# Second gather buffer so that tile 1's embedding rows are fetched early, with layer-1 chunks redistributed between the transposes

A Trainium2 kernel in raw Bass, reviewed for correctness before it was run.

## The reference

~~~python
import numpy as np
import jax
import jax.numpy as jnp
def _softmax(x, axis=-1):
    return jax.nn.softmax(x, axis=axis)
def _gelu(x):
    return jax.nn.gelu(x, approximate=True)
def _silu(x):
    return jax.nn.silu(x)
def _sigmoid(x):
    return jax.nn.sigmoid(x)
def _layernorm(x, axis=-1, eps=1e-05):
    m = jnp.mean(x, axis=axis, keepdims=True)
    v = jnp.var(x, axis=axis, keepdims=True)
    return (x - m) / jnp.sqrt(v + eps)
def _scatter_add(tgt, idx, src, axis=0):
    return tgt.at[idx].add(src)
def _segment_sum(src, seg, n):
    return jax.ops.segment_sum(src, seg, n)
kernel_name = 'mk_dlrm_tower_d1_rec_r8_202139'
def setup_inputs(seed: int=0):
    np.random.seed(seed)
    _w = jnp.asarray
    def _rec_inputs():
        import jax
        import jax.numpy as jnp
        _tk = jax.random.key(seed)
        ids = jnp.stack([jax.random.randint(jax.random.fold_in(_tk, 200 + f), (512,), 0, v, jnp.int32) for f, v in enumerate([1250, 125000, 1000, 1000, 1250, 1000, 1250, 12500, 1000, 1250, 1250, 12500, 12500, 1000, 1000, 12500, 1250, 1000, 1250, 1000, 12500, 1250, 1250, 1250, 12500, 1250])], axis=1)
        tbl_0 = 0.05 * jax.random.normal(jax.random.fold_in(_tk, 500 + 0), (1250, 128), jnp.float32)
        tbl_1 = 0.05 * jax.random.normal(jax.random.fold_in(_tk, 500 + 1), (125000, 128), jnp.float32)
        tbl_2 = 0.05 * jax.random.normal(jax.random.fold_in(_tk, 500 + 2), (1000, 128), jnp.float32)
        tbl_3 = 0.05 * jax.random.normal(jax.random.fold_in(_tk, 500 + 3), (1000, 128), jnp.float32)
        tbl_4 = 0.05 * jax.random.normal(jax.random.fold_in(_tk, 500 + 4), (1250, 128), jnp.float32)
        tbl_5 = 0.05 * jax.random.normal(jax.random.fold_in(_tk, 500 + 5), (1000, 128), jnp.float32)
        tbl_6 = 0.05 * jax.random.normal(jax.random.fold_in(_tk, 500 + 6), (1250, 128), jnp.float32)
        tbl_7 = 0.05 * jax.random.normal(jax.random.fold_in(_tk, 500 + 7), (12500, 128), jnp.float32)
        tbl_8 = 0.05 * jax.random.normal(jax.random.fold_in(_tk, 500 + 8), (1000, 128), jnp.float32)
        tbl_9 = 0.05 * jax.random.normal(jax.random.fold_in(_tk, 500 + 9), (1250, 128), jnp.float32)
        tbl_10 = 0.05 * jax.random.normal(jax.random.fold_in(_tk, 500 + 10), (1250, 128), jnp.float32)
        tbl_11 = 0.05 * jax.random.normal(jax.random.fold_in(_tk, 500 + 11), (12500, 128), jnp.float32)
        tbl_12 = 0.05 * jax.random.normal(jax.random.fold_in(_tk, 500 + 12), (12500, 128), jnp.float32)
        tbl_13 = 0.05 * jax.random.normal(jax.random.fold_in(_tk, 500 + 13), (1000, 128), jnp.float32)
        tbl_14 = 0.05 * jax.random.normal(jax.random.fold_in(_tk, 500 + 14), (1000, 128), jnp.float32)
        tbl_15 = 0.05 * jax.random.normal(jax.random.fold_in(_tk, 500 + 15), (12500, 128), jnp.float32)
        tbl_16 = 0.05 * jax.random.normal(jax.random.fold_in(_tk, 500 + 16), (1250, 128), jnp.float32)
        tbl_17 = 0.05 * jax.random.normal(jax.random.fold_in(_tk, 500 + 17), (1000, 128), jnp.float32)
        tbl_18 = 0.05 * jax.random.normal(jax.random.fold_in(_tk, 500 + 18), (1250, 128), jnp.float32)
        tbl_19 = 0.05 * jax.random.normal(jax.random.fold_in(_tk, 500 + 19), (1000, 128), jnp.float32)
        tbl_20 = 0.05 * jax.random.normal(jax.random.fold_in(_tk, 500 + 20), (12500, 128), jnp.float32)
        tbl_21 = 0.05 * jax.random.normal(jax.random.fold_in(_tk, 500 + 21), (1250, 128), jnp.float32)
        tbl_22 = 0.05 * jax.random.normal(jax.random.fold_in(_tk, 500 + 22), (1250, 128), jnp.float32)
        tbl_23 = 0.05 * jax.random.normal(jax.random.fold_in(_tk, 500 + 23), (1250, 128), jnp.float32)
        tbl_24 = 0.05 * jax.random.normal(jax.random.fold_in(_tk, 500 + 24), (12500, 128), jnp.float32)
        tbl_25 = 0.05 * jax.random.normal(jax.random.fold_in(_tk, 500 + 25), (1250, 128), jnp.float32)
        _rk = jax.random.fold_in(_tk, 7)
        r_dense_x = -0.000514642 + 1.00011 * jax.random.normal(jax.random.fold_in(_rk, 101), (512, 128), jnp.float32)
        W_top1 = 0.0456912 * jax.random.normal(jax.random.fold_in(_tk, 801), (479, 512), jnp.float32)
        W_top2 = 0.0441942 * jax.random.normal(jax.random.fold_in(_tk, 802), (512, 256), jnp.float32)
        W_top3 = 0.0625 * jax.random.normal(jax.random.fold_in(_tk, 803), (256, 1), jnp.float32)
        b_top1 = jnp.zeros((512,), jnp.float32)
        b_top2 = jnp.zeros((256,), jnp.float32)
        return (r_dense_x, ids, tbl_0, tbl_1, tbl_2, tbl_3, tbl_4, tbl_5, tbl_6, tbl_7, tbl_8, tbl_9, tbl_10, tbl_11, tbl_12, tbl_13, tbl_14, tbl_15, tbl_16, tbl_17, tbl_18, tbl_19, tbl_20, tbl_21, tbl_22, tbl_23, tbl_24, tbl_25, W_top1, b_top1, W_top2, b_top2, W_top3)
    r_dense_x, ids, tbl_0, tbl_1, tbl_2, tbl_3, tbl_4, tbl_5, tbl_6, tbl_7, tbl_8, tbl_9, tbl_10, tbl_11, tbl_12, tbl_13, tbl_14, tbl_15, tbl_16, tbl_17, tbl_18, tbl_19, tbl_20, tbl_21, tbl_22, tbl_23, tbl_24, tbl_25, W_top1, b_top1, W_top2, b_top2, W_top3 = _rec_inputs()
    def _L0_rec_setup():
        import jax, jax.numpy as jnp
        import numpy as np
        F = 26
        D = 128
        B = 2048
        _TRIU_I, _TRIU_J = np.triu_indices(F + 1, k=1)
        _TRIU_I = jnp.asarray(_TRIU_I)
        _TRIU_J = jnp.asarray(_TRIU_J)
        key = jax.random.key(seed)
        k1, k2 = jax.random.split(key)
        sparse_x = jax.random.normal(k1, (B, F, D), dtype=jnp.float32)
        dense_x = jax.random.normal(k2, (B, D), dtype=jnp.float32)
        return {'sparse_x': sparse_x, 'dense_x': dense_x}
    _L0_rec_all = _L0_rec_setup()
    _L0_rec_in = {k: v for k, v in _L0_rec_all.items() if k in ()}
    del _L0_rec_all
    return {'r_dense_x': r_dense_x, 'ids': ids, 'tbl_0': tbl_0, 'tbl_1': tbl_1, 'tbl_2': tbl_2, 'tbl_3': tbl_3, 'tbl_4': tbl_4, 'tbl_5': tbl_5, 'tbl_6': tbl_6, 'tbl_7': tbl_7, 'tbl_8': tbl_8, 'tbl_9': tbl_9, 'tbl_10': tbl_10, 'tbl_11': tbl_11, 'tbl_12': tbl_12, 'tbl_13': tbl_13, 'tbl_14': tbl_14, 'tbl_15': tbl_15, 'tbl_16': tbl_16, 'tbl_17': tbl_17, 'tbl_18': tbl_18, 'tbl_19': tbl_19, 'tbl_20': tbl_20, 'tbl_21': tbl_21, 'tbl_22': tbl_22, 'tbl_23': tbl_23, 'tbl_24': tbl_24, 'tbl_25': tbl_25, 'W_top1': W_top1, 'b_top1': b_top1, 'W_top2': W_top2, 'b_top2': b_top2, 'W_top3': W_top3}
def reference(r_dense_x, ids, tbl_0, tbl_1, tbl_2, tbl_3, tbl_4, tbl_5, tbl_6, tbl_7, tbl_8, tbl_9, tbl_10, tbl_11, tbl_12, tbl_13, tbl_14, tbl_15, tbl_16, tbl_17, tbl_18, tbl_19, tbl_20, tbl_21, tbl_22, tbl_23, tbl_24, tbl_25, W_top1, b_top1, W_top2, b_top2, W_top3):
    import jax
    import jax.numpy as jnp
    def _L0_rec_ref(sparse_x, dense_x):
        import jax, jax.numpy as jnp
        import numpy as np
        F = 26
        D = 128
        B = 2048
        _TRIU_I, _TRIU_J = np.triu_indices(F + 1, k=1)
        _TRIU_I = jnp.asarray(_TRIU_I)
        _TRIU_J = jnp.asarray(_TRIU_J)
        combined = jnp.concatenate([sparse_x, dense_x[:, None, :]], axis=1)
        interact = jnp.einsum('bfd,bgd->bfg', combined, combined)
        return interact[:, _TRIU_I, _TRIU_J]
    e = jnp.stack([tbl_0[ids[:, 0]], tbl_1[ids[:, 1]], tbl_2[ids[:, 2]], tbl_3[ids[:, 3]], tbl_4[ids[:, 4]], tbl_5[ids[:, 5]], tbl_6[ids[:, 6]], tbl_7[ids[:, 7]], tbl_8[ids[:, 8]], tbl_9[ids[:, 9]], tbl_10[ids[:, 10]], tbl_11[ids[:, 11]], tbl_12[ids[:, 12]], tbl_13[ids[:, 13]], tbl_14[ids[:, 14]], tbl_15[ids[:, 15]], tbl_16[ids[:, 16]], tbl_17[ids[:, 17]], tbl_18[ids[:, 18]], tbl_19[ids[:, 19]], tbl_20[ids[:, 20]], tbl_21[ids[:, 21]], tbl_22[ids[:, 22]], tbl_23[ids[:, 23]], tbl_24[ids[:, 24]], tbl_25[ids[:, 25]]], axis=1)
    z = _L0_rec_ref(e, r_dense_x)
    z = z.reshape(z.shape[0], -1)
    h = jnp.concatenate([z, r_dense_x], axis=1)
    h = jnp.maximum(h @ W_top1 + b_top1, 0.0)
    h = jnp.maximum(h @ W_top2 + b_top2, 0.0)
    y = h @ W_top3
    return y
_drawn_inputs = setup_inputs
def setup_inputs(seed=0):
    import zlib
    import numpy as np
    out = dict(_drawn_inputs(seed))
    spreads = {'b_top1': (0.0, 0.1), 'b_top2': (0.0, 0.1)}
    factors = {}
    for name, (base, spread) in spreads.items():
        noise = np.random.default_rng([zlib.crc32(name.encode()), seed]).standard_normal(out[name].shape)
        drawn = base * np.exp(spread * noise) if base else spread * noise
        out[name] = jnp.asarray(drawn.astype(out[name].dtype))
    for name, factor in factors.items():
        out[name] = (out[name] * factor).astype(out[name].dtype)
    return out
~~~

## The kernel before

This version passed the check below.

~~~python
import concourse.bass as bass
from concourse import mybir
from contextlib import ExitStack
ALU = mybir.AluOpType
ACT = mybir.ActivationFunctionType
F32 = mybir.dt.float32
F32R = mybir.dt.float32r
I32 = mybir.dt.int32
U32 = mybir.dt.uint32
P = 128
BANK = 512
NF = 26
NV = NF + 1
HALF = NV // 2
SLOT = 32
SLOTS = P // SLOT
GT = 4
SHARED = SLOTS - 1
ALONE = NV - 2 * SHARED * GT
TG = 4
QB = 16
WARM = 23
EARLY = 8
LATE = 2
def feature_order(n_rows):
    by_size = sorted(range(NF), key=lambda f: n_rows[f])
    early, late = by_size[:EARLY], by_size[EARLY:EARLY + LATE]
    gathered = [f for f in range(NF) if f not in early + late]
    return gathered, late, early
def lower_column(r, g):
    return 1 + SHARED * g + r if r < SHARED else HALF * g
def has_upper(r, c, a):
    return r < SHARED and (a < c or a > c + HALF)
def dlrm_tower(nc, xT, ids, ids_rows, tables, upper, w1, w1x, b1, w2, b2, w3, out):
    B = ids.shape[0]
    D = xT.shape[0]
    N1, N2 = w2.shape
    C1, C2 = N1 // P, N2 // P
    NT = B // P
    QN = P // SLOTS
    QH = QN // QB
    gathered_f, late_f, early_f = feature_order([a.shape[0] for a in tables])
    GF = gathered_f + late_f
    PF = early_f + late_f
    NPF = len(PF)
    NG = len(gathered_f)
    entry = [LATE + i for i in range(EARLY)] + list(range(LATE))
    DENSE = NPF
    def groups(n):
        return [range(a, min(a + TG, n)) for a in range(0, n, TG)]
    GROUPS_0, GROUPS = groups(NG + LATE), groups(NG)
    LAST = len(GROUPS) - 1
    AFTER_PICK = {EARLY - 1 - len(GROUPS_0) + k: k for k in range(len(GROUPS_0))}
    L1_AFTER = {1: (0,), 2:(1,2), LAST: (3,), }
    assert C1 == 4 and C2 == 2
    W_AFTER = EARLY - 1
    AHEAD = 4
    KP = 125
    PLACES = [tables[f].shape[0] // KP for f in PF]
    R_MAX = max(PLACES)
    assert all(KP * r == tables[f].shape[0] for r, f in zip(PLACES, PF))
    assert len(set(PLACES[:EARLY])) == 1 and len(set(PLACES[EARLY:])) <= 1
    HOTS = [sum(r - 1 for r in PLACES[:i]) for i in range(NPF)]
    assert D == P and QB * NV <= BANK and B <= BANK
    ctx = ExitStack()
    with ctx:
        def sb(name, shape, dt=F32):
            return ctx.enter_context(nc.sbuf_tensor(name, shape, dt))
        def pb(name, shape):
            return ctx.enter_context(nc.psum_tensor(name, shape, F32))
        def sem(name):
            return ctx.enter_context(nc.semaphore(name))
        ident = sb("ident", [P, P])
        row_id = [sb(f"row_id{s}", [KP, R_MAX], I32) for s in range(2)]
        minus_row = [sb(f"minus_row{s}", [KP, 1]) for s in range(2)]
        apart = sb("apart", [KP, 2, B])
        idx = sb("idx", [P, NT, NF], I32)
        picks = sb("picks", [KP, NPF, B], I32)
        tbl = sb("tbl", [KP, AHEAD, R_MAX, D])
        tbl_hi = sb("tbl_hi", [KP, 2, R_MAX, D], F32R)
        tbl_lo = sb("tbl_lo", [KP, 2, R_MAX, D], F32R)
        hot = [sb(f"hot{i}", [KP, R_MAX, B], F32R) for i in range(2)]
        px = sb("px", [D, NPF + 1, B])
        w1_sb = sb("w1_sb", [P, GT, N1])
        w1x_sb = sb("w1x_sb", [D, N1])
        w2_sb = sb("w2_sb", [P, C1, N2])
        w3_sb = sb("w3_sb", [P, C2])
        b1_sb = sb("b1_sb", [P, C1])
        b2_sb = sb("b2_sb", [P, C2])
        rows = sb("rows", [P, NG + LATE, D])
        upper_sb = sb("upper_sb", [P, GT], I32)
        vT = sb("vT", [D, P, NV])
        z_sb = sb("z_sb", [P, GT, P])
        h1_sb = sb("h1_sb", [P, C1, P])
        h2_sb = sb("h2_sb", [P, C2, P])
        y_sb = sb("y_sb", [P, NT])
        tr_ps = [pb(f"tr_ps{i}", [P, TG, P]) for i in range(2)]
        z_ps = pb("z_ps", [P, QH, BANK])
        h1_ps = [pb(f"h1_ps{s}", [P, BANK]) for s in range(2)]
        h2_ps = [pb(f"h2_ps{m}", [P, BANK]) for m in range(C2)]
        y_ps = h2_ps[0][:, P:P + 1]
        ids_loaded = sem("ids_loaded")
        picks_loaded = [sem(f"picks_loaded{i}") for i in range(NPF)]
        tbl_loaded = [sem(f"tbl_loaded{i}") for i in range(NPF)]
        w_loaded = sem("w_loaded")
        x_loaded = sem("x_loaded")
        ident_zero = sem("ident_zero")
        ident_made = sem("ident_made")
        row_id_made = sem("row_id_made")
        z_cleared = sem("z_cleared")
        hi_made = sem("hi_made")
        lo_made = sem("lo_made")
        minus_row_made = sem("minus_row_made")
        hot_made = sem("hot_made")
        apart_made = sem("apart_made")
        last_hot_made = sem("last_hot_made")
        picked = sem("picked")
        pick_kept = sem("pick_kept")
        gathered = [sem(f"gathered{k}") for k in range(len(GROUPS_0))]
        transposed = [sem(f"transposed{k}") for k in range(len(GROUPS_0))]
        vt_copied = [sem(f"vt_copied{k}") for k in range(len(GROUPS_0))]
        px_placed = sem("px_placed")
        z_made = [sem(f"z_made{h}") for h in range(QH)]
        lower_moved = [[sem(f"lower_moved{h}_{j}") for j in range(SLOTS)] for h in range(QH)]
        z_moved = sem("z_moved")
        h1_made = [sem(f"h1_made{c}") for c in range(C1)]
        h1_kept = [sem(f"h1_kept{c}") for c in range(C1)]
        h2_made = [sem(f"h2_made{m}") for m in range(C2)]
        h2_kept = [sem(f"h2_kept{m}") for m in range(C2)]
        y_made = sem("y_made")
        y_kept = sem("y_kept")
        stored = sem("stored")
        N_W = 7
        block = ctx.enter_context(nc.Block())
        def pick_cols(i):
            return slice(0 if i < EARLY else P, B)
        @block.sync
        def _(sp):
            sp.dma_start(idx[:, :, :], ids.rearrange("(p t) f -> p t f", t=NT)).then_inc(ids_loaded, 16)
            for i, f in enumerate(PF):
                sp.dma_start(picks[:, i, :], ids_rows[i:i + 1, :].broadcast_to([KP, B])).then_inc(picks_loaded[i], 16)
                if i >= AHEAD:
                    sp.wait_ge(hi_made, i - AHEAD + 1)
                    sp.wait_ge(lo_made, i - AHEAD + 1)
                sp.dma_start(tbl[:, i % AHEAD, 0:PLACES[i], :], tables[f].rearrange("(p r) d -> p r d", p=KP))\
                    .then_inc(tbl_loaded[i], 16)
            sp.dma_start(px[:, DENSE, :], xT).then_inc(x_loaded, 16)
            sp.wait_ge(hi_made, W_AFTER)
            for dst, src in ((upper_sb, upper), (b1_sb, b1), (b2_sb, b2), (w3_sb, w3), (w1x_sb, w1x), (w1_sb, w1),
                             (w2_sb, w2.rearrange("(c p) n -> p c n", p=P))):
                sp.dma_start(dst[:], src).then_inc(w_loaded, 16)
            sp.wait_ge(y_kept, NT)
            sp.dma_start(out.rearrange("(p t) o -> p (t o)", t=NT), y_sb[:, :]).then_inc(stored, 16)
            sp.wait_ge(stored, 16)
        @block.gpsimd
        def _(pool):
            for s in range(2):
                pool.iota(row_id[s][:, :], [[1, R_MAX]], base=0, channel_multiplier=PLACES[-s]).then_inc(row_id_made, 1)
            pool.wait_ge(ident_zero, 1)
            pool.affine_select(out=ident[:, :], in_=ident[:, :], compare_op=ALU.not_equal, fill=1.0,
                               base=0, pattern=[[-1, P]], channel_multiplier=1).then_inc(ident_made, 1)
            pool.wait_ge(ids_loaded, 16)
            for t in range(NT):
                for k, group in enumerate(GROUPS if t else GROUPS_0):
                    if t:
                        pool.wait_ge(transposed[k], t)
                    for u in group:
                        pool.indirect_dma_start(
                            rows[:, u, :], None, tables[GF[u]],
                            bass.IndirectOffsetOnAxis(idx[:, t, GF[u]:GF[u] + 1].bitcast(U32), 0),
                        ).then_inc(gathered[k], 16)
        @block.tensor
        def _(pe):
            def pick(i):
                R, cols = PLACES[i], pick_cols(i)
                acc = h1_ps[i % 2][:, cols]
                if i >= 2:
                    pe.wait_ge(pick_kept, i - 1)
                pe.wait_ge(hi_made, i + 1)
                for r in range(R):
                    if r < R - 1:
                        pe.wait_ge(hot_made, HOTS[i] + r + 1)
                    else:
                        pe.wait_ge(last_hot_made, i + 1)
                    nc.tensor.matmul(acc, tbl_hi[:, i % 2, r, :], hot[i % 2][:, r, cols], start=(r == 0), stop=False)
                pe.wait_ge(lo_made, i + 1)
                for r in range(R):
                    last = nc.tensor.matmul(acc, tbl_lo[:, i % 2, r, :], hot[i % 2][:, r, cols],
                                            start=False, stop=(r == R - 1))
                last.then_inc(picked, 1)
            def transpose(t, k, of_tile, before):
                pe.wait_ge(gathered[k], 16 * (len(GROUPS_0[k]) + t * len(GROUPS[k])) if before else 16 * len(of_tile[k]))
                if k >= 2:
                    pe.wait_ge(vt_copied[k - 2], t + 1)
                elif before:
                    pe.wait_ge(vt_copied[max(j for j in range(len(before)) if j % 2 == k)], t)
                for i, u in enumerate(of_tile[k]):
                    last = nc.tensor.transpose(tr_ps[k % 2][:, i, :], rows[:, u, :], ident[:, :])
                last.then_inc(transposed[k], 1)
            def interact(t, of_tile):
                for k in range(len(of_tile)):
                    pe.wait_ge(vt_copied[k], t + 1)
                pe.wait_ge(px_placed, t + 1)
                for q in range(QN):
                    for j in range(SLOTS):
                        v = vT[:, QN * j + q, :]
                        c = NV * (q % QB)
                        last = nc.tensor.matmul(z_ps[SLOT * j:SLOT * j + NV, q // QB, c:c + NV], v, v,
                                                start=True, stop=True)
                    if q % QB == QB - 1:
                        last.then_inc(z_made[q // QB], 1)
            def layer1(t, chunks):
                for c in chunks:
                    n = slice(P * c, P * c + P)
                    acc = h1_ps[c % 2][:, P * (c // 2):P * (c // 2) + P]
                    if c >= 2:
                        pe.wait_ge(h1_kept[c - 2], t + 1)
                    nc.tensor.matmul(acc, w1x_sb[:, n], px[:, DENSE, bass.ds(P * t, P)], start=True, stop=False)
                    if c == 0:
                        pe.wait_ge(z_moved, t + 1)
                    for g in range(GT):
                        last = nc.tensor.matmul(acc, w1_sb[:, g, n], z_sb[:, g, :], start=False, stop=(g == GT - 1))
                    last.then_inc(h1_made[c], 1)
            def layer2(t):
                for m in range(C2):
                    for c in range(C1):
                        if m == 0:
                            pe.wait_ge(h1_kept[c], t + 1)
                        last = nc.tensor.matmul(h2_ps[m][:, 0:P], w2_sb[:, c, P * m:P * m + P],
                                                h1_sb[:, c, :], start=(c == 0), stop=(c == C1 - 1))
                    last.then_inc(h2_made[m], 1)
            def layer3(t):
                for m in range(C2):
                    pe.wait_ge(h2_kept[m], t + 1)
                    last = nc.tensor.matmul(y_ps, h2_sb[:, m, :], w3_sb[:, m:m + 1],
                                            start=(m == 0), stop=(m == C2 - 1))
                last.then_inc(y_made, 1)
            pe.wait_ge(ident_made, 1)
            for i in range(WARM):
                nc.tensor.transpose(tr_ps[0][:, i % TG, :], ident[:, :], ident[:, :])
            for i in range(EARLY):
                pick(i)
                if i in AFTER_PICK:
                    transpose(0, AFTER_PICK[i], GROUPS_0, None)
            for k in range(2):
                transpose(1, k, GROUPS, GROUPS_0)
            interact(0, GROUPS_0)
            for i in range(EARLY, NPF):
                pick(i)
            def step(t, first):
                for k in range(len(GROUPS)):
                    if not (first and k < 2):
                        transpose(t, k, GROUPS, GROUPS)
                    if k == 1 and first:
                        pe.wait_ge(w_loaded, 16 * N_W)
                        pe.wait_ge(pick_kept, NPF)
                    elif k == 1:
                        layer3(t - 2)
                    if k in L1_AFTER:
                        layer1(t - 1, L1_AFTER[k])
                interact(t, GROUPS)
                layer2(t - 1)
            step(1, True)
            with pe.Fori(2, NT) as t:
                step(t, False)
            layer1(NT - 1, (0,))
            layer3(NT - 2)
            layer1(NT - 1, (1, 2, 3))
            layer2(NT - 1)
            layer3(NT - 1)
        def copy_group(eng, copy, t, k, of_tile):
            eng.wait_ge(transposed[k], t + 1)
            g = of_tile[k]
            copy(vT[:, :, g[0]:g[-1] + 1].rearrange("d p f -> d f p"), tr_ps[k % 2][:, 0:len(g), :])\
                .then_inc(vt_copied[k], 1)
        def z_part(h, j, r, upper):
            n = GT if r < SHARED else ALONE
            c = lower_column(r, 0) + upper * HALF
            stride = lower_column(r, 1) - lower_column(r, 0)
            src = z_ps[SLOT * j:SLOT * j + NV, h, 0:QB * NV]\
                .rearrange("f (q g) -> f g q", g=NV)[:, c:c + stride * (n - 1) + 1:stride]
            at = QN * j + QB * h
            dst = z_sb[SLOT * r:SLOT * r + NV, 0:n, at:at + QB]
            return dst, src
        @block.vector
        def _(dve):
            copy = nc.vector.tensor_copy
            def keep_h1(t, c):
                dve.wait_ge(h1_made[c], t + 1)
                nc.vector.tensor_scalar(h1_sb[:, c, :], h1_ps[0][:, P * (c // 2):P * (c // 2) + P], b1_sb[:, c:c + 1],
                                        0.0, ALU.add, ALU.max).then_inc(h1_kept[c], 1)
            def place_upper(t):
                for h in range(QH):
                    for j in range(SLOTS):
                        dve.wait_ge(w_loaded, 16 * N_W)
                        dve.wait_ge(lower_moved[h][j], t + 1)
                        for r in range(SHARED):
                            dst, src = z_part(h, j, r, True)
                            mask = upper_sb[SLOT * r:SLOT * r + NV, :].unsqueeze(2).broadcast_to([NV, GT, QB])
                            last = nc.vector.copy_predicated(dst, mask, src)
                last.then_inc(z_moved, 1)
            nc.vector.memset(ident[:, :], 0.0).then_inc(ident_zero, 1)
            nc.vector.memset(z_sb[:, :, :], 0.0).then_inc(z_cleared, 1)
            dve.wait_ge(row_id_made, 2)
            for s in range(2):
                R = PLACES[-s]
                nc.vector.tensor_scalar(minus_row[s][:, :], row_id[s][:, R - 1:R], -1.0, None, ALU.mult)\
                    .then_inc(minus_row_made, 1)
            for i in range(NPF):
                R, cols = PLACES[i], pick_cols(i)
                dve.wait_ge(picks_loaded[i], 16)
                if i >= 2:
                    dve.wait_ge(picked, i - 1)
                for r in range(R - 1):
                    nc.vector.tensor_scalar(hot[i % 2][:, r, cols], picks[:, i, cols], row_id[i >= EARLY][:, r:r + 1], None,
                                            ALU.is_equal).then_inc(hot_made, 1)
                dve.wait_ge(hi_made, i + 1)
                nc.vector.tensor_tensor(tbl_lo[:, i % 2, 0:R, :], tbl[:, i % AHEAD, 0:R, :], tbl_hi[:, i % 2, 0:R, :].bitcast(F32),
                                        ALU.subtract).then_inc(lo_made, 1)
            dve.wait_ge(z_made[QH - 1], 1)
            copy_group(dve, copy, 1, 0, GROUPS)
            place_upper(0)
            def step(t, first):
                if not first:
                    copy_group(dve, copy, t, 0, GROUPS)
                keep_h1(t - 1, 0)
                copy_group(dve, copy, t, 2, GROUPS)
                keep_h1(t - 1, 2)
                for k in range(4, len(GROUPS), 2):
                    copy_group(dve, copy, t, k, GROUPS)
                place_upper(t)
            step(1, True)
            with dve.Fori(2, NT) as t:
                step(t, False)
            for c in (0, 2):
                keep_h1(NT - 1, c)
        @block.scalar
        def _(act):
            def copy(dst, src):
                return nc.scalar.activation(dst, src, ACT.Copy)
            def place_px(t):
                copy(vT[:, :, NG:NV].rearrange("d p f -> d f p"), px[:, :, bass.ds(P * t, P)]).then_inc(px_placed, 1)
            def move_lower(t):
                for h in range(QH):
                    act.wait_ge(z_made[h], t + 1)
                    for j in range(SLOTS):
                        for r in range(SLOTS):
                            dst, src = z_part(h, j, r, False)
                            last = copy(dst, src)
                        last.then_inc(lower_moved[h][j], 1)
            def keep_h1(t, c):
                act.wait_ge(h1_made[c], t + 1)
                nc.scalar.activation(h1_sb[:, c, :], h1_ps[1][:, P * (c // 2):P * (c // 2) + P], ACT.Relu,
                                     bias=b1_sb[:, c:c + 1]).then_inc(h1_kept[c], 1)
            def keep_h2(t):
                for m in range(C2):
                    act.wait_ge(h2_made[m], t + 1)
                    nc.scalar.activation(h2_sb[:, m, :], h2_ps[m][:, 0:P], ACT.Relu,
                                         bias=b2_sb[:, m:m + 1]).then_inc(h2_kept[m], 1)
            def keep_y(t):
                act.wait_ge(y_made, t + 1)
                copy(y_sb[:, bass.ds(t, 1)], y_ps).then_inc(y_kept, 1)
            def keep_pick(i):
                act.wait_ge(picked, i + 1)
                if i < EARLY:
                    first = copy(vT[:, :, NG + entry[i]], h1_ps[i % 2][:, 0:P])
                    if i == EARLY - 1:
                        first.then_inc(px_placed, 1)
                copy(px[:, entry[i], pick_cols(i)], h1_ps[i % 2][:, pick_cols(i)]).then_inc(pick_kept, 1)
                if i in AFTER_PICK:
                    copy_group(act, copy, 0, AFTER_PICK[i], GROUPS_0)
            def prepare_pick(i):
                R, cols, s = PLACES[i], pick_cols(i), int(i >= EARLY)
                act.wait_ge(tbl_loaded[i], 16)
                if i >= 2:
                    act.wait_ge(picked, i - 1)
                copy(tbl_hi[:, i % 2, 0:R, :], tbl[:, i % AHEAD, 0:R, :]).then_inc(hi_made, 1)
                act.wait_ge(picks_loaded[i], 16)
                act.wait_ge(minus_row_made, s + 1)
                nc.scalar.activation(apart[:, i % 2, cols], picks[:, i, cols], ACT.Abs, bias=minus_row[s][:, :])\
                    .then_inc(apart_made, 1)
                act.wait_ge(apart_made, i + 1)
                nc.scalar.activation(hot[i % 2][:, R - 1, cols], apart[:, i % 2, cols], ACT.Relu, bias=1.0, scale=-1.0)\
                    .then_inc(last_hot_made, 1)
            for i in range(EARLY):
                prepare_pick(i)
                if i >= 2:
                    keep_pick(i - 2)
            act.wait_ge(x_loaded, 16)
            copy(vT[:, :, NF], px[:, DENSE, 0:P])
            for i in range(EARLY, NPF):
                keep_pick(i - 2)
                prepare_pick(i)
            for i in range(NPF - 2, EARLY):
                keep_pick(i)
            act.wait_ge(z_cleared, 1)
            move_lower(0)
            for i in range(max(NPF - 2, EARLY), NPF):
                keep_pick(i)
            act.wait_ge(pick_kept, NPF)
            act.wait_ge(w_loaded, 16 * N_W)
            def step(t, layer3_due):
                copy_group(act, copy, t, 1, GROUPS)
                if layer3_due:
                    keep_y(t - 2)
                place_px(t)
                keep_h1(t - 1, 1)
                copy_group(act, copy, t, 3, GROUPS)
                keep_h1(t - 1, 3)
                move_lower(t)
                keep_h2(t - 1)
            step(1, False)
            with act.Fori(2, NT) as t:
                step(t, True)
            keep_y(NT - 2)
            for c in (1, 3):
                keep_h1(NT - 1, c)
            keep_h2(NT - 1)
            keep_y(NT - 1)
def kernel(**inputs):
    import numpy as np
    import concourse.bacc as bacc
    from concourse.bass_utils import run_bass_kernel_spmd
    nc = bacc.Bacc("TRN2", target_bir_lowering=False, num_devices=1)
    arrays = {}
    def dram(name, a):
        arrays[name] = np.ascontiguousarray(a)
        return nc.dram_tensor(name, a.shape, mybir.dt.from_np(a.dtype), kind="ExternalInput").ap()
    x = np.asarray(inputs["r_dense_x"])
    ids = np.asarray(inputs["ids"])
    tables = [np.asarray(inputs[f"tbl_{i}"]) for i in range(NF)]
    W1 = np.asarray(inputs["W_top1"])
    NT = x.shape[0] // P
    gathered, late, early = feature_order([a.shape[0] for a in tables])
    order = gathered + late + early + [NF]
    pair = {fg: n for n, fg in enumerate(zip(*(i.tolist() for i in np.triu_indices(NV, k=1))))}
    w1 = np.zeros((P, GT, W1.shape[1]), W1.dtype)
    upper = np.zeros((P, GT), np.int32)
    left = dict(pair)
    for g in range(GT):
        for r in range(SLOTS if g < ALONE else SHARED):
            for a in range(NV):
                c = lower_column(r, g)
                at = SLOT * r + a, g
                upper[at] = has_upper(r, c, a)
                c += HALF * upper[at]
                n = left.pop((min(order[a], order[c]), max(order[a], order[c])), None)
                if n is not None:
                    w1[at] = W1[n]
    assert not left
    def by_tile(a):
        return a.reshape(a.shape[0], P, NT).transpose(0, 2, 1).reshape(a.shape)
    args = [dram("xT", by_tile(x.T)), dram("ids", ids), dram("ids_rows", by_tile(ids.T[early + late])),
            [dram(f"tbl_{i}", a) for i, a in enumerate(tables)],
            dram("upper", upper), dram("w1", w1), dram("w1x", W1[len(pair):]),
            dram("b1", np.asarray(inputs["b_top1"]).reshape(-1, P).T),
            dram("w2", np.asarray(inputs["W_top2"])),
            dram("b2", np.asarray(inputs["b_top2"]).reshape(-1, P).T),
            dram("w3", np.asarray(inputs["W_top3"]).reshape(-1, P).T)]
    out = nc.dram_tensor("y", (x.shape[0], 1), F32, kind="ExternalOutput").ap()
    dlrm_tower(nc, *args, out)
    return run_bass_kernel_spmd(nc, [arrays], core_ids=[0]).results[0]["y"]
~~~

## The change

The kernel gathers embedding rows for four batch tiles, transposes them, forms pairwise products and runs a three-layer MLP. This version adds a second `rows` buffer so that tile 1's gathers need not wait until tile 0's rows have been transposed. Tile 2 returns to the first buffer and waits only for tile 0's transposes of the same group. Layer-1 chunk 2 also moves from after transpose group 2 to after group 3, so that the last copies overlap more matmul work.

~~~diff
--- before.py
+++ after.py
@@ -50,9 +50,9 @@
         return [range(a, min(a + TG, n)) for a in range(0, n, TG)]
     GROUPS_0, GROUPS = groups(NG + LATE), groups(NG)
     LAST = len(GROUPS) - 1
     AFTER_PICK = {EARLY - 1 - len(GROUPS_0) + k: k for k in range(len(GROUPS_0))}
-    L1_AFTER = {1: (0,), 2:(1,2), LAST: (3,), }
+    L1_AFTER = {1: (0, ), 2:(1,), LAST: (2,3)}
     assert C1 == 4 and C2 == 2
     W_AFTER = EARLY - 1
     AHEAD = 4
     KP = 125
@@ -86,9 +86,9 @@
         w2_sb = sb("w2_sb", [P, C1, N2])
         w3_sb = sb("w3_sb", [P, C2])
         b1_sb = sb("b1_sb", [P, C1])
         b2_sb = sb("b2_sb", [P, C2])
-        rows = sb("rows", [P, NG + LATE, D])
+        rows = [sb(f"rows{s}", [P, NG + LATE, D]) for s in range(2)]
         upper_sb = sb("upper_sb", [P, GT], I32)
         vT = sb("vT", [D, P, NV])
         z_sb = sb("z_sb", [P, GT, P])
         h1_sb = sb("h1_sb", [P, C1, P])
@@ -161,13 +161,13 @@
                                base=0, pattern=[[-1, P]], channel_multiplier=1).then_inc(ident_made, 1)
             pool.wait_ge(ids_loaded, 16)
             for t in range(NT):
                 for k, group in enumerate(GROUPS if t else GROUPS_0):
-                    if t:
-                        pool.wait_ge(transposed[k], t)
+                    if t >= 2:
+                        pool.wait_ge(transposed[k], 1 if t == 2 else t)
                     for u in group:
                         pool.indirect_dma_start(
-                            rows[:, u, :], None, tables[GF[u]],
+                            rows[t == 1][:, u, :], None, tables[GF[u]],
                             bass.IndirectOffsetOnAxis(idx[:, t, GF[u]:GF[u] + 1].bitcast(U32), 0),
                         ).then_inc(gathered[k], 16)
         @block.tensor
         def _(pe):
@@ -187,9 +187,9 @@
                 for r in range(R):
                     last = nc.tensor.matmul(acc, tbl_lo[:, i % 2, r, :], hot[i % 2][:, r, cols],
                                             start=False, stop=(r == R - 1))
                 last.then_inc(picked, 1)
-            def transpose(t, k, of_tile, before):
+            def transpose(t, k, of_tile, before, rows=rows[0]):
                 pe.wait_ge(gathered[k], 16 * (len(GROUPS_0[k]) + t * len(GROUPS[k])) if before else 16 * len(of_tile[k]))
                 if k >= 2:
                     pe.wait_ge(vt_copied[k - 2], t + 1)
                 elif before:
@@ -242,16 +242,16 @@
                 pick(i)
                 if i in AFTER_PICK:
                     transpose(0, AFTER_PICK[i], GROUPS_0, None)
             for k in range(2):
-                transpose(1, k, GROUPS, GROUPS_0)
+                transpose(1, k, GROUPS, GROUPS_0, rows[1])
             interact(0, GROUPS_0)
             for i in range(EARLY, NPF):
                 pick(i)
             def step(t, first):
                 for k in range(len(GROUPS)):
                     if not (first and k < 2):
-                        transpose(t, k, GROUPS, GROUPS)
+                        transpose(t, k, GROUPS, GROUPS, rows[first])
                     if k == 1 and first:
                         pe.wait_ge(w_loaded, 16 * N_W)
                         pe.wait_ge(pick_kept, NPF)
                     elif k == 1:
~~~

## The check

The check is the build for the chip, then a run in the instruction-level simulator with its race detector on. The run must end, and the outputs must be finite and agree with the reference within bounds. The ways it can end:

A. it passes
B. a data race: two accesses to the same memory (SBUF, PSUM or DRAM) that nothing orders, a PSUM bank conflict among them
C. a semaphore race: a wait that different increments can meet, or an increment or clear that is not ordered with a wait and can change what the wait sees
D. deadlock or hang: instructions wait on each other for ever, whether the build finds the cycle, the simulator stops, or the run times out
E. NaN or inf turns up in an output or on the way
F. wrong values: finite, but they differ from the reference by more than the check allows
G. a read of memory that was never written or still holds another tile's data, or an access out of bounds
H. the build refuses the kernel: no space, an operand or instruction that the hardware rules do not allow, or a check of the builder such as low-precision accumulation
I. the chip stops the program with an error

## The review, before the run

**Gather semaphores (least trusted).** Pool issues the gathers, and each ends in `.then_inc(gathered[k], 16)`. The semaphore is chosen by group only, not by tile or buffer. PE waits for `16 * len(of_tile[k])` on tile 0 and for `16 * (len(GROUPS_0[k]) + t * len(GROUPS[k]))` afterwards.

With `NG` = 16 and `LATE` = 2, `GROUPS_0` has sizes 4, 4, 4, 4, 2 and `GROUPS` has 4, 4, 4, 4. For k = 0..3 the PE thresholds are 64, 128, 192 and 256.

Before the change, tile t's gathers waited for `transposed[k] >= t`. PE raises that only after it has passed its gather wait for tile t-1. So at most one tile's increments were outstanding on `gathered[k]`, and each threshold needed every one of them.

Now the guard is `if t >= 2`. Pool issues tile 0's 18 gathers and then tile 1's 16 without a wait. For `gathered[0]`, 64 increments from tile 0 and 64 from tile 1 can be in flight before PE evaluates `>= 64`. For example, 60 from tile 0 and 4 from tile 1 satisfy it while a tile 0 row is still missing.

Issue order on Pool does not close this. The Trainium skill's page "DMA: Bandwidth & Descriptors" says the engines of a transfer finish independently, that sharing a queue does not order completions, and that each in-flight slot needs its own semaphore.

The same hole appears one tile later. Tile 2 waits for `1 if t == 2 else t`, so for `transposed[k] >= 1`, which proves only that tile 0 was transposed. Its 64 increments can then meet PE's tile 1 wait for 128. Tile 3 waits for 3, which follows PE's tile 2 wait, so it is safe. The pick and table loads use one semaphore per transfer (`picks_loaded[i]`, `tbl_loaded[i]`); the gathers do not have that protection.

**Data in `rows`.** The buffers are separated correctly. Tile 1 writes `rows[1]`, and all four of its groups are read from there: k = 0, 1 through the explicit `rows[1]`, k = 2, 3 through `rows[first]` with `first` true. Tiles 2 and 3 use `rows[0]`. Tile 2's overwrite follows tile 0's read through `transposed[k] >= 1`, and tile 3's follows tile 2's through 3. The exposed relation is read-after-gather, because the ambiguous count is its only guard. A premature read would also be a data race, but the ambiguous wait is the more direct report.

**Python scoping.** The default `rows=rows[0]` is evaluated in the enclosing function, where `rows` is the list. `rows[t == 1]` uses a Python integer `t`. Both are safe.

**Layer-1 move.** Chunks 0, 1, 2 and 3 each still run once per step. Chunk 2 waits for `h1_kept[0]`, which DVE raises before copy 2. Transpose 3 needs only `vt_copied[1]` from ACT and the gather. DVE's `keep_h1(t - 1, 2)` waits for a PE chunk that no longer precedes transpose 3, but nothing in that transpose needs it. No cycle forms.

**PSUM.** Chunks 0 and 2 share `h1_ps[0]`, and chunks 1 and 3 share `h1_ps[1]`. The `h1_kept[c - 2]` waits still keep PE off a bank being read. `layer2` waits for all four chunks before the next tile. The alternation of `tr_ps` is unchanged.

**z_sb and h1_sb.** Moving chunk 2 keeps it before `interact(t)`, so `z_made` still follows the last read of the previous `z_sb`. `h1_sb` is rewritten only after PE has passed the previous `layer2`.

**Space.** The extra buffer is 18 × 128 × 4 = 9216 bytes per partition. The total is about 178 KiB, under the roughly 208 KiB usable.

**Numerics and initialisation.** The matmul arithmetic is untouched, and every row read is also gathered. The simulator may land the gathers in an order that gives correct values; the race check is the hazard.

Chances: A 0.21, B 0.06, C 0.68, D 0.01, E 0.01, F 0.01, G 0.01, H 0.01, I 0.00.

Forecast: C.

## The result

The version failed with a semaphore race.

~~~text
SemaphoreRace: PE (I-418) waits for semaphore $135 gathered0 >= 64, which can be met by Pool (I-108) (incremented it to 16), Pool (I-111) (incremented it to 32), Pool (I-114) (incremented it to 48), Pool (I-117) (incremented it to 64) and also by Pool (I-162) (incremented it to 80), Pool (I-165) (incremented it to 96), Pool (I-168) (incremented it to 112), Pool (I-171) (incremented it to 128): on hardware the wait may pass after either.
~~~

## The repair

A later version passed the same check. Against the failing version:

~~~diff
--- before.py
+++ after.py
@@ -116,7 +116,7 @@
         last_hot_made = sem("last_hot_made")
         picked = sem("picked")
         pick_kept = sem("pick_kept")
-        gathered = [sem(f"gathered{k}") for k in range(len(GROUPS_0))]
+        gathered = [[sem(f"gathered{s}_{k}") for k in range(len(GROUPS_0))] for s in range(2)]
         transposed = [sem(f"transposed{k}") for k in range(len(GROUPS_0))]
         vt_copied = [sem(f"vt_copied{k}") for k in range(len(GROUPS_0))]
         px_placed = sem("px_placed")
@@ -168,7 +168,7 @@
                         pool.indirect_dma_start(
                             rows[t == 1][:, u, :], None, tables[GF[u]],
                             bass.IndirectOffsetOnAxis(idx[:, t, GF[u]:GF[u] + 1].bitcast(U32), 0),
-                        ).then_inc(gathered[k], 16)
+                        ).then_inc(gathered[t == 1][k], 16)
         @block.tensor
         def _(pe):
             def pick(i):
@@ -188,14 +188,16 @@
                     last = nc.tensor.matmul(acc, tbl_lo[:, i % 2, r, :], hot[i % 2][:, r, cols],
                                             start=False, stop=(r == R - 1))
                 last.then_inc(picked, 1)
-            def transpose(t, k, of_tile, before, rows=rows[0]):
-                pe.wait_ge(gathered[k], 16 * (len(GROUPS_0[k]) + t * len(GROUPS[k])) if before else 16 * len(of_tile[k]))
+            def transpose(t, k, of_tile, before):
+                s = int(before is GROUPS_0)
+                looped = before is GROUPS
+                pe.wait_ge(gathered[s][k], 16 * ((t - 1) * len(GROUPS[k]) + len(GROUPS_0[k])) if looped else 16 * len(of_tile[k]))
                 if k >= 2:
                     pe.wait_ge(vt_copied[k - 2], t + 1)
                 elif before:
                     pe.wait_ge(vt_copied[max(j for j in range(len(before)) if j % 2 == k)], t)
                 for i, u in enumerate(of_tile[k]):
-                    last = nc.tensor.transpose(tr_ps[k % 2][:, i, :], rows[:, u, :], ident[:, :])
+                    last = nc.tensor.transpose(tr_ps[k % 2][:, i, :], rows[s][:, u, :], ident[:, :])
                 last.then_inc(transposed[k], 1)
             def interact(t, of_tile):
                 for k in range(len(of_tile)):
@@ -243,14 +245,14 @@
                 if i in AFTER_PICK:
                     transpose(0, AFTER_PICK[i], GROUPS_0, None)
             for k in range(2):
-                transpose(1, k, GROUPS, GROUPS_0, rows[1])
+                transpose(1, k, GROUPS, GROUPS_0)
             interact(0, GROUPS_0)
             for i in range(EARLY, NPF):
                 pick(i)
             def step(t, first):
                 for k in range(len(GROUPS)):
                     if not (first and k < 2):
-                        transpose(t, k, GROUPS, GROUPS, rows[first])
+                        transpose(t, k, GROUPS, GROUPS_0 if first else GROUPS)
                     if k == 1 and first:
                         pe.wait_ge(w_loaded, 16 * N_W)
                         pe.wait_ge(pick_kept, NPF)
~~~

## Which parts matter

Each of these was run through the same check:

- only the part of the repair at lines 246 to 246 (from `transpose(1, k, GROUPS, GROUPS_0, rows[1])`) of the failing version: failed with a semaphore race, as before
- only the part of the repair at lines 253 to 253 (from `transpose(t, k, GROUPS, GROUPS, rows[first])`) of the failing version: failed with a semaphore race, as before

## Why

**The lines.** In the failing version Pool no longer waits before tile 1's gathers. The guard is `if t >= 2:`, and the second buffer `rows[t == 1]` makes the overwrite itself safe. Every gather still ends in `.then_inc(gathered[k], 16)`, so tiles 0 and 1 raise the same semaphore for a group. The buffer was doubled and the counter was not.

**The arithmetic.** `NG` is 16 and `LATE` is 2, so `GROUPS_0` covers 18 gathers in groups of 4, 4, 4, 4 and 2, and `GROUPS` covers 16 in four groups of 4. PE's tile 0 wait on group 0 is `16 * len(of_tile[k])`, which is 64. Its tile 1 wait there is 16 * (4 + 4) = 128. The message's `gathered0 >= 64` is therefore tile 0's wait.

Pool's first four increments of `gathered0`, to 16, 32, 48 and 64, are tile 0's. The next four, to 80, 96, 112 and 128, are tile 1's. The numbers fit this: the four tile 0 gathers shown stand 3 apart, and 18 gathers at that spacing lead from I-108 to I-162.

No wait lies between the two sets on Pool. All eight transfers can be in flight before PE has passed its wait. The message counts whole transfers in issue order, but on hardware early completions from tile 1 can supply part of the 64 while a tile 0 row is still missing.

Before the change, tile 1 waited for `transposed[k]` to reach 1. PE raises that only after passing its `gathered[k]` wait, so tile 1's increments could not meet tile 0's wait.

**The repair.** `gathered` becomes two lists, and the increment becomes `.then_inc(gathered[t == 1][k], 16)`. Set 1 receives tile 1 only, and its wait of 64 needs all four transfers. Set 0 receives tiles 0, 2 and 3, with waits of 64, 128 and 192 for groups 0 to 3.

Tile 2's gathers follow `transposed[k]` reaching 1, hence PE's wait of 64. Tile 3's follow `transposed[k]` reaching 3, hence PE's wait of 128. Each threshold again has one set of increments that can meet it. This is a cure, not a silencing of the check.

The failing version had a second opening of the same kind. Tile 2's gathers wait only for tile 0's transposes, so on the shared semaphore they could meet PE's tile 1 wait of 128. The message does not reach it. The repair closes it too, because tile 1's wait is now on set 1.

**The parts.** Each of the two call-site edits alone (`transpose(1, k, GROUPS, GROUPS_0, rows[1])` and `transpose(t, k, GROUPS, GROUPS, rows[first])`) still gave the semaphore race. They leave the shared semaphore in place. Within the whole repair the first drops an argument that `transpose` no longer takes, and the second carries information: the `before` argument now selects the set and the buffer through `s = int(before is GROUPS_0)`.

The allocation, the increment and the wait form the cure and depend on one another. No run shows them without the call-site edits. Passing the choice through `before` instead of a `rows` argument is plumbing.

The `L1_AFTER` change has nothing to do with the fault, since the repaired version keeps it and passes. The second `rows` buffer also stays.

**Not settled.** Whether the failing version's outputs would have been right is not shown, nor is whether the checker would have reported the tile 2 opening next.

## On a chip

Yes, it could do harm: PE could transpose rows that have not landed and compute wrong interactions. This rests on the Trainium skill's page "DMA: Bandwidth & Descriptors", which reports stale data on trn2 when two DMAs in flight share one semaphore; this kernel on a chip is not run.

## The review in hindsight

The forecast was right and named the mechanism that the tool reported. The deciding step was to ask what the removed Pool wait had protected besides the buffer. The review noted that the semaphore was "chosen by group only, not by tile or buffer", and that `if t >= 2` lets 64 + 64 increments be in flight before PE evaluates `>= 64`. The message lists these as eight increments of 16.

It also separated the two roles of the old wait. It found the data in `rows` correctly split between the buffers and still did not let that close the question of the counter. The choice of C over B held: it argued that a premature read is a data race too, but that the ambiguous wait is the more direct report.

The tile 2 opening that it described follows from the code. The message neither confirms nor denies it, and the repair removes it. Its finding that the layer-1 move is harmless agrees with the repaired version, which keeps that move.

## What to carry to other kernels

When a buffer is doubled so that a wait before a DMA can be dropped, list everything that wait ordered. It often also kept one batch of completions from counting toward the previous batch's threshold on a shared semaphore.

For each wait on a DMA semaphore, add up every increment that can be issued before the wait passes, those already landed included; if the sum exceeds the wait's threshold, give each in-flight slot its own semaphore. Issue order on one queue does not make the counts safe.
